# A change to a kernel

A Trainium2 kernel in raw Bass for eight cores. Each change is traced through the code before it is run; then its result is given, and at the end why.

## The inputs

From the reference program:

~~~python
kernel_name = 'mk_recurrent_d1_jaxref_1024_638c44'
def setup_inputs(seed: int = 0):
    np.random.seed(seed)
    _w = jnp.asarray
    def _L0_attn_setup():
        import jax, jax.numpy as jnp
        import numpy as np
        D_MODEL = 1024
        N_HEADS = 16
        def get_freqs(seq, n_dim):
            inv = 1.0 / 10000.0 ** (jnp.arange(0, n_dim, 2, dtype=jnp.float32) / n_dim)
            pos = jnp.arange(seq, dtype=jnp.float32)
            return pos[:, None] * inv[None, :]
        def rope(x, freq):
            xf = x.astype(jnp.float32)
            x1 = xf[..., 0::2]
            x2 = xf[..., 1::2]
            cos = jnp.cos(freq)[None, :, None, :]
            sin = jnp.sin(freq)[None, :, None, :]
            r1 = x1 * cos - x2 * sin
            r2 = x1 * sin + x2 * cos
            out = jnp.stack([r1, r2], axis=-1).reshape(x.shape)
            return out.astype(x.dtype)
        key = jax.random.key(seed)
        k1, k2, k3, k4, k5 = jax.random.split(key, 5)
        batch, seq = (2, 2048)
        x = jax.random.normal(k1, (batch, seq, D_MODEL), dtype=jnp.float16)
        scale = jnp.float16(0.02)
        qw = jax.random.normal(k2, (D_MODEL, D_MODEL), dtype=jnp.float16) * scale
        kw = jax.random.normal(k3, (D_MODEL, D_MODEL), dtype=jnp.float16) * scale
        vw = jax.random.normal(k4, (D_MODEL, D_MODEL), dtype=jnp.float16) * scale
        ow = jax.random.normal(k5, (D_MODEL, D_MODEL), dtype=jnp.float16) * scale
        return {'x': x, 'qw': qw, 'kw': kw, 'vw': vw, 'ow': ow}
    _L0_attn_in = _L0_attn_setup()
    def _L0_ffn_setup():
        import jax, jax.numpy as jnp
        import numpy as np
        K = 2
        key = jax.random.key(seed)
        k1, k2, k3, k4 = jax.random.split(key, 4)
        B, S, D, E, O = (4, 2048, 1024, 8, 1024)
        x = jax.random.normal(k1, (B, S, D), dtype=jnp.float32)
        Wg = jax.random.normal(k2, (E, D), dtype=jnp.float32) * 0.02
        We = jax.random.normal(k3, (E, O, D), dtype=jnp.float32) * (1.0 / np.sqrt(D))
        be = jax.random.normal(k4, (E, O), dtype=jnp.float32) * 0.01
        return {'x': x, 'Wg': Wg, 'We': We, 'be': be}
    _L0_ffn_in = _L0_ffn_setup()
    _d = {
        "L0_attn_x": _L0_attn_in["x"],
        "L0_attn_qw": _L0_attn_in["qw"],
        "L0_attn_kw": _L0_attn_in["kw"],
        "L0_attn_vw": _L0_attn_in["vw"],
        "L0_attn_ow": _L0_attn_in["ow"],
        "L0_ffn_Wg": _L0_ffn_in["Wg"],
        "L0_ffn_We": _L0_ffn_in["We"],
        "L0_ffn_be": _L0_ffn_in["be"],
    }
    _x0 = _d["L0_attn_x"]
    _d["L0_attn_x"] = jax.random.normal(jax.random.fold_in(jax.random.key(seed), 1), (16, 2048, 1024), dtype=_x0.dtype)
    del _x0
    return _d
~~~

## The kernel

This version passes the check below. Parts that the changes do not touch are left out, as marked.

~~~python
import contextlib
import numpy as np
import concourse.bass as bass
import concourse.mybir as mybir
from concourse.bass_utils import run_bass_kernel_spmd
F32 = mybir.dt.float32
F16 = mybir.dt.float16
I32 = mybir.dt.int32
ALU = mybir.AluOpType
AF = mybir.ActivationFunctionType
AX = mybir.AxisListType
NCORE = 8
D = 1024
S = 2048
NSEQ = 2
T = NSEQ * S
NT = T // 128
NTS = S // 128
NH = 16
HD = 64
NCH = 8
NE = 8
NQG = 4
NG = T // 512
NSLOT = T * 2 // 128 + NE - 1
NROW = NSLOT * 128
EPS16 = float(np.float16(1e-5))
NHP = NH // 2
VP = 192
XG = 4
NGRP = (NSLOT + XG - 1) // XG
SC = 1.0 / 32.0
YR = 8
GA = 5
POOL_ADDS = 28
FRONT_TO = 100
OUT_FROM = 270
RAW = 7
LAST_TILES = 4
MOE_LEAD = 2 * XG
LEAD_PAIRS = 14
LEAD_PART = 0.6
W_LATE = [2 * c + 1 for c in range(NCH)]
LATE_AT = {(i, 0, NCH - 1): x for i, x in enumerate((3, 5, 11, 13, 15))}
MOE_SPLIT = (NSLOT // XG - 1) * XG
QK = [(g, pr) for g in range(GA) for pr in range(8)]
for _lo in (0, 4):
    QK += [(g, pr) for g in range(GA, NG) for pr in range(_lo, _lo + 4)]
USE = [8 * i for i in range(GA)] + [8 * GA + 4 * i for i in range(6)]
USE_OF = [max(u for u in range(len(USE)) if USE[u] <= gp) for gp in range(64)]
USE_LAST = [(USE + [64])[u + 1] - 1 for u in range(len(USE))]
SCATTER = (list(range(8)) + list(range(14, 20)) + list(range(8, 14))
           + list(range(20, NT)))
GATE_ORDER = (0, 1, 2, 4, 5, 6, 3, 7)
TURNS = {}
GATES = {}
def _turn(slot, pos, t, gated=True):
    TURNS.setdefault((slot, pos), []).append((t, gated))
    if gated:
        nxt = (slot, pos + 1) if pos < 15 else (slot + 1, 0)
        GATES.setdefault(nxt, []).append(t)
for _i in range(4):
    _turn(0, 10 + _i, 4 + _i)
# ... lines 64 to 73 left out
SUMS = {(0, 10): 0, (0, 15): 1, (1, 5): 2, (1, 10): 3, (1, 15): 4, (2, 7): 5,
        (2, 11): 6}
SCALE = {(0, 8): (4, 5), (0, 9): (6, 7), (0, 14): (8, 9), (0, 15): (10, 11),
# ... lines 77 to 79 left out
PIECES = {}
# ... lines 81 to 84 left out
STAT_ORDER = (2, 4, 5, 6, 3, 7)
ROOT = {(0, 12): 2, (1, 1): 4, (1, 6): 5, (1, 11): 6, (2, 0): 3, (2, 5): 7}
RC = {t: t + 1 for t in range(4)}
# ... lines 88 to 90 left out
TURN_SEQ = [(t, True) for t in range(4)]
# ... lines 92 to 94 left out
SCALE_SEQ = [0, 1, 2, 3]
# ... lines 96 to 98 left out
SCALED = {t: i + 1 for i, t in enumerate(SCALE_SEQ)}
GATE_SEQ = [t for g in GATE_ORDER for t in range(4 * g, 4 * g + 4)]
def first_col(qg, kc):
    return max(0, kc - 4 * qg) * 128
VISITS = ([(hu, (0, 1, 2, 3)) for hu in range(NHP)]
          + [(hu, (0, 1, 2)) for hu in range(NHP, 2 * NHP)]
          + [(hu, (3,)) for hu in range(NHP, 2 * NHP)])
STEPS = []
UNITS = []
VLAST = []
for _v, (_hu, _qgs) in enumerate(VISITS):
    for _qg in _qgs:
        _u = len(UNITS)
        _n0 = len(STEPS)
        for _kc in range(4 * _qg + 4):
            STEPS.append((_u, _v, _hu, _qg, _kc))
        UNITS.append((_v, _hu, _qg, _n0, len(STEPS) - 1))
    VLAST.append(len(STEPS) - 1)
N = len(STEPS)
NI = N // 2
DIAG = {n: i for i, n in enumerate(
    n for n in range(N) if STEPS[n][4] >= 4 * STEPS[n][3])}
VFIRST = [0] + [n + 1 for n in VLAST[:-1]]
def make_plan():
    front = []
    for t in range(4 * (GA + 1), NT):
        front.append(("tr", (t,)))
    front += [("wm", (0,)), ("wm", (1,))]
    def v_atoms(g):
        return [("v", (t, half, c)) for t in range(4 * g, 4 * g + 4)
                for half in range(2) for c in range(NCH)]
    def qk_atoms(gps):
        return [("qk", (gp, ab, c)) for gp in gps for ab in range(2)
                for c in range(NCH)]
# ... lines 133 to 135 left out
    front += qk_atoms(range(8 * GA + 12, 64))
    front.append(("fdone", 0))
    def m_unit(j, half):
        return [("moe", (j, half, c)) for c in range(NCH)]
    def o_unit(j, half):
        return [("o", (j, half, c)) for c in range(NCH)]
# ... lines 142 to 144 left out
    moe += [m_unit(j, 0) for j in range(MOE_SPLIT, NSLOT)]
    moe.append([("half0", 0)])
    moe += [m_unit(j, 1) for j in range(MOE_SPLIT, NSLOT)]
    moe.append([("begin", 0)])
    outs = [o_unit(j, half) for j in range(NT) for half in range(2)]
    g_units = [("g", (j, half)) for j in range(NT) for half in range(2)]
# ... lines 151 to 156 left out
    def load(n):
        w = 512 - first_col(STEPS[n][3], STEPS[n][4])
        act = 2 * w * 0.00083 + 0.07
        pe = 3 * w * 0.00042 + 0.05
        return act, pe
    act, pe = [], []
    for i in range(NI):
        a0, p0 = load(2 * i)
        a1, p1 = load(2 * i + 1)
        tail = i >= 2 and STEPS[2 * i - 2][0] != STEPS[2 * i - 3][0]
        act.append(a0 + a1 + (1.7 if tail else 0.0))
        pe.append(p0 + p1)
    quota = [0.0] * NI
    def spread(lo_i, hi_i, n):
        lo, hi = 0.0, 20.0
        for _ in range(60):
            lam = (lo + hi) / 2
            got = sum(max(0.0, (lam * act[i] - pe[i]) / 0.216)
                      for i in range(lo_i, hi_i))
            lo, hi = (lam, hi) if got < n else (lo, lam)
        for i in range(lo_i, hi_i):
            quota[i] = max(0.0, (lo * act[i] - pe[i]) / 0.216)
# ... lines 179 to 201 left out
    def try_aload(i):
        nonlocal a_next
        while ("half0" in seen and a_next < NG
               and (a_next < 2 or o_done >= 4 * (a_next - 2) + 3)
               and tb_done >= lastu[a_next]):
            plan.append(("aload", a_next))
            a_at[a_next] = i
            a_next += 1
    def try_gather(i):
        nonlocal y_next
        while ("begin" in seen and y_next < NT
               and (y_next < YR or (o_done >= y_next - YR
                                    and f_next > min(y_next - YR, RAW - 1)))):
            plan.append(("gather", y_next))
            y_ok[y_next] = i + (8 + y_next if y_next < YR else 6)
            y_next += 1
    def put(i, atom):
        nonlocal o_done
        kind, j = atom
        plan.append((kind, j))
        if kind in ("half0", "begin"):
            seen[kind] = i
            try_aload(i)
            try_gather(i)
        if kind == "g" and j[1] == 1:
            gated.append([j[0], 0, i])
        if kind == "o" and j[1:] == (1, NCH - 1):
            o_done = j[0]
            try_aload(i)
            try_gather(i)
    def ready(unit, i):
        if unit[0][0] != "o":
            return True
        j = unit[0][1][0]
        if j // 4 not in a_at or a_at[j // 4] > i - 4:
            return False
        return j < RAW or (f_next >= RAW and zs_at.get(j, i) < i)
    def choose(i):
        nonlocal g_last
        a_g = (len(gated) < 4 and g_units
               and y_ok.get(g_units[0][1][0], i + 1) <= i)
        other = units and ready(units[0], i)
        if a_g and not (g_last and other):
            g_last = True
            return [g_units.pop(0)]
        g_last = False
        return units.pop(0) if other else None
    def act_ops(i, most):
        nonlocal f_next
        done = 0
        for x in list(gated):
            k, stage, at = x
            if stage == 3:
                if at < i:
                    plan.append(("zs", k))
                    zs_at[k] = i
                    gated.remove(x)
            elif at < i or stage > 0:
                while x[1] < 3 and done < most:
                    plan.append(("act", (k, x[1])))
                    x[1], x[2] = x[1] + 1, i
                    done += 1
        if f_next < RAW and zs_at.get(f_next, i) < i and o_done >= f_next:
            plan.append(("fin", f_next))
            f_next += 1
            try_gather(i)
    for i in range(NI + 1):
        if i < NI:
            plan.append(("S", i))
        if due_x is not None:
            plan.append(("tailx", due_x))
            due_x = None
        act_ops(i, 3 if len(gated) > 2 else 2)
        if i < NI:
            credit += quota[i]
        while credit >= 1.0 and (units or open_) and i < NI:
            if not open_:
                open_ = choose(i) or []
                if not open_:
                    break
            atom = open_.pop(0)
            put(i, atom)
            if atom[0] == "fdone":
# ... lines 285 to 288 left out
        if i < NI and 2 * i in DIAG:
            plan.append(("cau", i))
        if i >= 1:
            plan.append(("pv", i - 1))
            n1 = 2 * i - 1
            u, v = STEPS[n1][0], STEPS[n1][1]
            for (d, ub) in [x for x in due_b if x[0] <= i]:
                plan.append(("tailb", ub))
                tb_done = ub
            due_b = [x for x in due_b if x[0] > i]
            try_aload(i)
            if UNITS[u][4] == n1:
                plan.append(("taila", u))
                due_x = u
                due_b.append((i + 2, u))
                if VLAST[v] == n1 and v + 2 < len(VISITS):
                    plan.append(("load", v + 2))
    plan.append(("tailx", due_x))
    for (d, ub) in due_b:
        plan.append(("tailb", ub))
        tb_done = ub
    try_aload(NI)
    k = NI + 1
    while units or open_:
        open_ = open_ or choose(k) or []
        if not open_:
# ... lines 315 to 317 left out
            continue
        put(k, open_.pop(0))
    return plan
def unit_of(kind, j):
    if kind in ("v", "qk", "moe", "o"):
        return (kind, j[0], j[1])
    if kind in ("tr", "wm"):
        return (kind, j[0], 0)
    if kind == "g":
        return (kind, j[0], j[1])
    return None
PLAN = make_plan()
UID = {}
for _kind, _j in PLAN:
    _u = unit_of(_kind, _j)
    if _u is not None and _u not in UID:
        UID[_u] = len(UID)
MOE_N = {}
# ... lines 336 to 338 left out
def bank(*u):
    return UID[u] % 2, UID[u] // 2
def build_nc():
    nc = bass.Bass("TRN2", target_bir_lowering=False)
    x_h = nc.dram_tensor("x_c", [T, D], F16, kind="ExternalInput").ap()
    qw_h = nc.dram_tensor("qw", [D, D], F16, kind="ExternalInput").ap()
    kw_h = nc.dram_tensor("kw", [D, D], F16, kind="ExternalInput").ap()
    vw_h = nc.dram_tensor("vw", [D, D], F16, kind="ExternalInput").ap()
    ow_h = nc.dram_tensor("ow", [D, D], F16, kind="ExternalInput").ap()
    wg_h = nc.dram_tensor("wg", [NE, D], F32, kind="ExternalInput").ap()
    we_h = nc.dram_tensor("we", [16, 128, NE * 512], F32,
                          kind="ExternalInput").ap()
    be_h = nc.dram_tensor("be", [NE, D], F32, kind="ExternalInput").ap()
    rope_h = nc.dram_tensor("c_rope", [4, 128, 1536], F32,
                            kind="ExternalInput").ap()
    tri_h = nc.dram_tensor("c_tri", [128, 128], F16, kind="ExternalInput").ap()
    idn_h = nc.dram_tensor("c_idn", [128, 128], F16, kind="ExternalInput").ap()
    rc_h = nc.dram_tensor("c_rt", [128, 9 + NSLOT], F32,
                          kind="ExternalInput").ap()
    out_h = nc.dram_tensor("out_c", [T, D], F32, kind="ExternalOutput").ap()
    we16 = nc.dram_tensor("we16", [16, 128, NE * 512], F16,
                          kind="Internal").ap()
    q_sp = nc.dram_tensor("q_sp", [NSEQ, 4, 2, 128, S], F16,
                          kind="Internal").ap()
    k_sp = nc.dram_tensor("k_sp", [NSEQ, 4, 2, 128, S], F16,
                          kind="Internal").ap()
    v_sp = nc.dram_tensor("v_sp", [NSEQ, NHP, 128, NTS, VP], F16,
                          kind="Internal").ap()
    at_sp = nc.dram_tensor("at_sp", [NSEQ, D, S], F16, kind="Internal").ap()
    wmT_sp = nc.dram_tensor("wmT_sp", [NE, T], F16, kind="Internal").ap()
    xs_sp = nc.dram_tensor("xs_sp", [NROW, D], F16, kind="Internal").ap()
    sl_sp = nc.dram_tensor("sl_sp", [NROW, 8], F32, kind="Internal").ap()
    y_sp = nc.dram_tensor("y_sp", [NROW, D], F32, kind="Internal").ap()
    ctx = contextlib.ExitStack()
    with ctx:
        sbt = lambda name, shape, dt: ctx.enter_context(
            nc.sbuf_tensor(name, shape, dt))[:]
        AR = sbt("AR", [128, 102400], F16)
        ar0 = nc.sbuf_base - 204800
        def c16(off, cols):
            return AR[:, off // 2:off // 2 + cols]
        def c32(off, cols):
            return AR[:, off // 2:off // 2 + 2 * cols].bitcast(F32)
# ... lines 382 to 423 left out
        aT = [c16(32768 + 8192 * i, 4096) for i in range(2)]
        xt = [c16(106496 + 2048 * i, 1024) for i in range(4)]
        ot = [c32(114688 + 4096 * i, 1024) for i in range(3)]
        wmT2 = c16(139264, T)[0:8, :]
        raw = ([c32(16384 + 4096 * i, 1024) for i in range(4)]
# ... lines 429 to 466 left out
        PA = ctx.enter_context(nc.psum_tensor("PA", [128, 1024], F32))[:]
        PB = ctx.enter_context(nc.psum_tensor("PB", [128, 1024], F32))[:]
        PV2 = ctx.enter_context(nc.psum_tensor("PV2", [128, 1024], F32))[:]
        PC6 = ctx.enter_context(nc.psum_tensor("PC6", [128, 512], F32))[:]
        PC7 = ctx.enter_context(nc.psum_tensor("PC7", [128, 512], F32))[:]
# ... lines 472 to 474 left out
        one = lambda n: ctx.enter_context(nc.semaphore(n))
# ... lines 476 to 500 left out
        sxs, sys_, sy = ring("sxs", 2), ring("sys", 4), ring("sy", YR)
        s_fin = one("s_fin")
        saT, sxt, so = ring("saT", 2), ring("sxt", 4), ring("so", 3)
        s_sc, s_ex, s_cau, s_pv, s_pve = (one("s_sc"), one("s_ex"),
                                          one("s_cau"), one("s_pv"),
                                          one("s_pve"))
        s_ln, s_rb, s_att = one("s_ln"), one("s_rb"), one("s_att")
        s_cmb, s_sig, s_zs, s_ot = (one("s_cmb"), ring("s_sig", 3),
                                    one("s_zs"), one("s_ot"))
        s_mm, s_ev = ring("s_mm", 2), ring("s_ev", 2)
        d3 = lambda a: a.rearrange("q (t e) -> q t e", e=8)
# ... lines 512 to 517 left out
        def xnT_of(t):
            g = t // 4
            b = 2 if g == 6 else (0 if g == 7 else g % 2)
            return xnT[b].rearrange("p (c n) -> p c n", c=NCH)[
                :, :, (t % 4) * 128:(t % 4 + 1) * 128]
        def lhs_of(t, c):
            g = t // 4
            b = 2 if g == 6 else (0 if g == 7 else g % 2)
            return xnT[b][:, c * 512 + (t % 4) * 128:
                          c * 512 + (t % 4 + 1) * 128]
        def rhs_of(g, c):
            b = 2 if g == 6 else (0 if g == 7 else g % 2)
            return xnT[b][:, c * 512:(c + 1) * 512]
        def ev(e, *u):
            b, k = bank(*u)
            e.wait_ge(s_ev[b], k + 1)
        def sync_prog(e):
# ... lines 535 to 576 left out
            for kind, j in PLAN:
# ... lines 578 to 635 left out
                elif kind == "half0":
# ... lines 637 to 640 left out
                    for t in range(4):
                        e.dma_start(xt[t][:, :], x_h[rows(t), :]
                                    ).then_inc(sxt[t], 16)
                elif ((kind == "o" and j[1:] == (1, NCH - 1)
                       and j[0] >= RAW) or kind == "fin"):
                    t = j if kind == "fin" else j[0]
                    e.wait_ge(s_ot, t + 1)
                    e.dma_start(out_h[rows(t), :], ot[t % 3][:, :]
                                ).then_inc(so[t % 3], 16)
                    if t + 4 < NT:
                        e.dma_start(xt[t % 4][:, :], x_h[rows(t + 4), :]
                                    ).then_inc(sxt[t % 4], 16)
            for i in range(3):
                e.wait_ge(so[i], 16 * ((NT - i + 2) // 3))
        def load_x(e, g):
            e.dma_start(
                xn[:, 4 * g * D:4 * (g + 1) * D].rearrange(
                    "p (t d) -> p t d", t=4),
                x_h[512 * g:512 * (g + 1), :].rearrange(
                    "(t p) d -> p t d", p=128)).then_inc(sxg[g], 16)
        def load_tab(e, u):
            if u >= 2:
                e.wait_ge(s_add, USE_LAST[u - 2] + 1)
            e.dma_start(tab[u % 2][:, :], rope_h[QK[USE[u]][0] % 4, :, :]
                        ).then_inc(stab[u % 2], 16)
        def store_v(e, g):
            s, tg = g // 4, g % 4
            e.dma_start(
                v_sp[s, :, :, 4 * tg:4 * tg + 4, :].rearrange(
                    "h p t w -> p h (t w)"),
                vt.rearrange("q (h w) -> q h w", h=NHP)).then_inc(svs, 16)
        def store_qk(e, gp):
            g, pr = QK[gp]
            s, tg, jj = g // 4, g % 4, pr % 4
            sp = q_sp if pr < 4 else k_sp
            e.wait_ge(s_add, gp + 1)
            e.dma_start(
                sp[s, jj, :, :, tg * 512:(tg + 1) * 512
                   ].rearrange("r p n -> p r n"),
                stg[gp % 3].rearrange("p (r n) -> p r n", r=2)
            ).then_inc(sst[gp % 3], 16)
# ... lines 682 to 698 left out
        def load_xs(e, g):
            n = min(XG * 128, NROW - g * XG * 128)
            r0 = g * XG * 128
            e.dma_start(
                xsT[g % 2].rearrange("k (c n) -> k c n", c=NCH)[:, :, 0:n],
                xs_sp[r0:r0 + n, :], transpose=True).then_inc(sxs[g % 2], 16)
        def load_a(e, gi):
            b, s, tg = gi % 2, gi // 4, gi % 4
            last = max(u for u, un in enumerate(UNITS)
                       if un[1] // NHP == s and un[2] == tg)
            for p in range(2):
                e.wait_ge(sat[p], 16 * len(range(p, last + 1, 2)))
            if gi >= 2:
                ev(e, "o", 4 * (gi - 2) + 3, 0)
                ev(e, "o", 4 * (gi - 2) + 3, 1)
            e.dma_start(aT[b].rearrange("k (c q) -> k c q", c=NCH),
                        at_sp[s, :, tg * 512:(tg + 1) * 512].rearrange(
                            "(c k) q -> k c q", k=128)
                        ).then_inc(saT[b], 16)
        def gpsimd_prog(e):
# ... lines 719 to 722 left out
            def pool_add(gp):
                r2 = rot[gp % 2]
                if gp >= 3:
                    e.wait_ge(sst[gp % 3], 16 * (gp // 3))
                e.tensor_add(stg[gp % 3][:, :], r2[:, 0:1024],
                             r2[:, 1024:2048]).then_inc(s_add)
# ... lines 729 to 731 left out
                if gp == 2:
                    n = NSLOT - 64
                    e.dma_start(
                        xs_sp[64 * 128:NROW, :].rearrange(
                            "(i p) d -> p i d", p=128),
                        zer.unsqueeze(1).broadcast_to([128, n, D])
                    ).then_inc(szf, 16)
                    sl3 = sl_sp.rearrange("(p i) k -> p (i k)", p=128)
                    for h in range(2):
                        e.dma_start(sl3[:, 4 * NSLOT * h:4 * NSLOT * (h + 1)],
                                    zer.bitcast(F32)[:, 0:4 * NSLOT]
                                    ).then_inc(szd, 16)
                if gp >= 4 and gp % 3 == 1:
                    x = W_LATE[(gp - 4) // 3]
                    e.dma_start(we16[x, :, :], we_h[x, :, :],
                                max_dma_last_dim=4096).then_inc(scast, 16)
            bound = e.to_reg(NROW - 1)
            def zero_tails():
                e.wait_ge(s_zix, 1)
                for x in range(NE):
                    e.indirect_dma_start(
                        out=xs_sp[:, :],
                        out_offset=bass.IndirectOffsetOnAxis(
                            ap=zidx[:, x:x + 1], axis=0),
                        in_=zer[:, :], in_offset=None,
                        bounds_check=bound, oob_is_err=False
                    ).then_inc(szt, 16)
            e.wait_ge(s_pos, 1)
            e.wait_ge(szf, 16)
            for k, t in enumerate(SCATTER):
                for pi in (pos1i, pos2i):
                    e.indirect_dma_start(
                        out=xs_sp[:, :],
                        out_offset=bass.IndirectOffsetOnAxis(
                            ap=pi[:, t:t + 1], axis=0),
                        in_=xtile(t), in_offset=None,
                        bounds_check=bound, oob_is_err=False
                    ).then_inc(ssc[k // 4], 16)
                if k == 7:
                    zero_tails()
            def cast_in(x):
                e.dma_start(wcol[x][:, :], we_h[x, :, :],
                            max_dma_last_dim=4096).then_inc(swe2, 16)
            def gather(t):
                r = t % YR
                if t >= YR:
                    u = t - YR
                    if u < RAW:
                        e.wait_ge(s_fin, u + 1)
                    else:
                        ev(e, "o", u, 0)
                        ev(e, "o", u, 1)
                for pi, yb in ((pos1i, y1b), (pos2i, y2b)):
                    e.indirect_dma_start(
                        out=yb[r][:, :], out_offset=None, in_=y_sp[:, :],
                        in_offset=bass.IndirectOffsetOnAxis(
                            ap=pi[:, t:t + 1], axis=0),
                        bounds_check=bound, oob_is_err=False
                    ).then_inc(sy[r], 16)
            def send_weights(t):
                for q, wp in enumerate((w1p, w2p)):
                    e.indirect_dma_start(
                        out=sl_sp[:, :],
                        out_offset=bass.IndirectOffsetOnAxis(
                            ap=wp[:, t:t + 1], axis=0),
                        in_=meta[:, 2 * t + q:2 * t + q + 8],
                        in_offset=None,
                        bounds_check=bound, oob_is_err=False
                    ).then_inc(ssl[q], 16)
            def late_in(x):
                e.dma_start(wcol[x][:, :], we16[x, :, :]).then_inc(swe, 16)
            def residual(t):
                e.wait_ge(sxt[t % 4], 16 * (t // 4 + 1))
                e.tensor_add(ot[t % 3][:, :], ot[t % 3][:, :],
                             xt[t % 4][:, :]).then_inc(s_ot)
            for kind, j in PLAN:
                if kind == "qk" and j[1:] == (1, NCH - 1):
                    gp = j[0]
                    ev(e, "qk", gp, 0)
                    ev(e, "qk", gp, 1)
                    if 8 * GA < gp <= 8 * GA + 8:
                        for t in range(4 * (gp - 8 * GA - 1),
                                       4 * (gp - 8 * GA)):
                            send_weights(t)
                    if gp == 8 * GA:
                        e.wait_ge(ssc[5], 128)
                        e.wait_ge(s_tev, len(TURN_SEQ))
                        cast_in(0)
                        e.wait_ge(s_meta, 1)
                        e.wait_ge(szd, 32)
                    elif gp == 8 * GA + 2:
                        e.wait_ge(ssc[6], 128)
                        ev(e, "tr", 26, 0)
                        ev(e, "tr", 27, 0)
                        cast_in(2)
                    elif gp == 8 * GA + 4:
                        e.wait_ge(ssc[7], 128)
                        ev(e, "tr", 30, 0)
                        ev(e, "tr", 31, 0)
                        cast_in(4)
                    elif gp == 8 * GA + 8:
                        ev(e, "v", 31, 0)
                        ev(e, "v", 31, 1)
                        cast_in(6)
                        cast_in(8)
                    elif gp == 8 * GA + 11:
                        e.wait_ge(svs, 16 * NG)
                        cast_in(10)
                        cast_in(12)
                        cast_in(14)
                    elif gp == 8 * GA + 15:
                        e.wait_ge(scast, 128)
                        late_in(7)
                    elif gp == 8 * GA + 19:
                        late_in(9)
                elif kind == "fdone":
                    e.wait_ge(s_add, 64)
                    for i in range(3):
                        e.wait_ge(sst[i], 16 * len(range(i, 64, 3)))
                    late_in(1)
                elif kind == "moe" and j in LATE_AT:
                    ev(e, "moe", j[0], 0)
                    late_in(LATE_AT[j])
                elif kind == "half0":
                    ev(e, "moe", NSLOT - 1, 0)
                    e.dma_start(owS.rearrange("k (c n) -> k c n", c=NCH),
                                ow_h.rearrange("(c k) n -> k c n", k=128)
                                ).then_inc(sow, 16)
                elif kind == "begin":
                    ev(e, "moe", NSLOT - 1, 1)
                    for i in range(4):
                        e.wait_ge(sys_[i], 16 * len(range(i, 2 * NSLOT, 4)))
                elif kind == "aload":
                    load_a(e, j)
                elif kind == "gather":
                    gather(j)
                elif kind == "fin":
                    e.wait_ge(s_fin, j + 1)
                    residual(j)
                elif (kind == "o" and j[1:] == (1, NCH - 1)
                        and j[0] >= RAW):
                    ev(e, "o", j[0], 0)
                    ev(e, "o", j[0], 1)
                    residual(j[0])
        def vector_prog(e):
            e.memset(ones16[:, :], 1.0).then_inc(s_one)
            nb = [0]
            def bn(ins):
                ins.then_inc(s_bn)
                nb[0] += 1
            def tile_stats(t):
                for h in range(2):
                    o = 12 * (t % 4) + 6 * h
                    bn(e.bn_stats(bst[:, o:o + 6],
                                  xtile(t)[:, 512 * h:512 * h + 512]))
            def centre(lo, hi):
                e.wait_ge(s_bn, nb[0])
                for t in range(lo, hi):
                    o = 12 * (t % 4)
                    bn(e.bn_aggr(mv[:, 2 * t:2 * t + 2], bst[:, o:o + 12]))
                e.wait_ge(s_bn, nb[0])
                bn(e.tensor_copy(mvh[:, 2 * lo:2 * hi], mv[:, 2 * lo:2 * hi]))
                e.wait_ge(s_bn, nb[0])
                mk = mvh.rearrange("p (t k) -> p k t", k=2)[:, :, lo:hi]
                bn(e.tensor_scalar(mneg[:, lo:hi], mk[:, 0, :], -1.0, None,
                                   op0=ALU.mult))
                e.tensor_scalar(s16[:, lo:hi], mk[:, 1, :], EPS16, None,
                                op0=ALU.add).then_inc(s_s16)
                e.wait_ge(s_bn, nb[0])
                for t in range(lo, hi):
                    e.tensor_scalar(xtile(t), xtile(t), mneg[:, t:t + 1],
                                    None, op0=ALU.add).then_inc(s_xc)
            def invert(lo, hi):
                e.wait_ge(s_sqr, RC[lo])
                e.reciprocal(rcp[:, lo:hi], r16[:, lo:hi]).then_inc(s_rc)
            def pieces():
                for g in STAT_ORDER:
                    e.wait_ge(sxg[g], 16)
                    for t in range(4 * g, 4 * g + 4):
                        tile_stats(t)
                        yield
                    centre(4 * g, 4 * g + 4)
                    yield
                    invert(4 * g, 4 * g + 4)
            def gate_sum(q):
                g = GATE_ORDER[q]
                e.wait_ge(s_gate, 4 * (q + 1))
                e.tensor_reduce(
                    lgall[:, 32 * g:32 * g + 32].rearrange(
                        "p (t e) -> p t e", e=8),
                    PC7[:, 0:96].rearrange("p (t s e) -> p t e s", t=4, s=3),
                    axis=AX.X, op=ALU.add).then_inc(s_gev)
            def turned_by(gp, ab, PG):
                src = PG.unsqueeze(1).broadcast_to([128, 2, 512])
                tb = tab[USE_OF[gp] % 2].rearrange("p (k n) -> p k n", k=3)
                ro = rot[gp % 2][:, 1024 * ab:1024 * ab + 1024].rearrange(
                    "p (k n) -> p k n", k=2)
                return e.tensor_mul(ro, src, tb[:, 1 - ab:3 - ab, :])
            def new_use(gp):
                u = USE_OF[gp]
                if gp == USE[u]:
                    e.wait_ge(stab[u % 2], 16 * (u // 2 + 1))
                if gp >= 2:
                    e.wait_ge(s_add, gp - 1)
            def rope_add(gp):
                if gp >= 3:
                    e.wait_ge(sst[gp % 3], 16 * (gp // 3))
                if gp == POOL_ADDS:
                    e.wait_ge(s_add, POOL_ADDS)
                e.tensor_add(stg[gp % 3][:, :], rot[gp % 2][:, 0:1024],
                             rot[gp % 2][:, 1024:2048]).then_inc(s_add)
            def rope(gp):
                PG = PA if gp % 2 == 0 else PB
                new_use(gp)
                for ab in range(2):
                    e.wait_ge(s_qk, 2 * gp + ab + 1)
                    turned_by(gp, ab, PG[:, 512 * ab:512 * ab + 512]
                              ).then_inc(s_rope)
                if gp - 1 >= POOL_ADDS:
                    e.wait_ge(s_rope, 2 * gp)
                    rope_add(gp - 1)
# ... lines 953 to 976 left out
            def done(ins):
                ins.then_inc(s_rv)
                nv[0] += 1
# ... lines 980 to 997 left out
            def choose():
                e.wait_ge(s_gev, NG)
                e.wait_ge(srt, 16)
                top(lgall[:, :], oh1, v1a, edt)
                e.wait_ge(s_rv, nv[0])
                done(e.scalar_tensor_tensor(
                    l2a[:, :], oh1, -1e30, lgall[:, :], op0=ALU.mult,
                    op1=ALU.add))
                top(l2a[:, :], oh2, v2a, dent)
                e.wait_ge(s_rv, nv[0])
                e.tensor_sub(dst[:, :], v2a[:, :], v1a[:, :])
                e.tensor_add(msk16[:, :], oh1, oh2).then_inc(s_msk)
# ... lines 1010 to 1081 left out
                e.wait_ge(s_rv, nv[0])
                e.tensor_copy(eidx[0:1, 0:NSLOT], rts[0:1, 0:NSLOT]
                              ).then_inc(s_route)
            def weigh():
                e.wait_ge(s_edt, 1)
                e.tensor_scalar(dent[:, :], edt[:, :], 1.0, None, op0=ALU.add
                                ).then_inc(s_w)
                e.wait_ge(s_w, 1)
                e.reciprocal(w1t[:, :], dent[:, :]).then_inc(s_w)
                e.wait_ge(s_w, 2)
                e.tensor_mul(w2t[:, :], edt[:, :], w1t[:, :]).then_inc(s_w)
                e.tensor_copy(w116[:, :], w1t[:, :]).then_inc(s_w)
                e.wait_ge(s_w, 4)
                e.tensor_copy(w216[:, :], w2t[:, :]).then_inc(s_w)
                e.tensor_copy(w132[:, :], w116[:, :]).then_inc(s_w)
                e.wait_ge(s_w, 6)
                e.tensor_copy(w232[:, :], w216[:, :]).then_inc(s_w)
                e.tensor_tensor(d3(wm32[:, :]), d3(oh1), bc(w132[:, :]),
                                op=ALU.mult).then_inc(s_w)
                e.wait_ge(s_w, 8)
                e.tensor_tensor(d3(l2a[:, :]), d3(oh2), bc(w232[:, :]),
                                op=ALU.mult).then_inc(s_w)
                e.wait_ge(s_w, 9)
                e.tensor_add(wm16[:, :], wm32[:, :], l2a[:, :]
                             ).then_inc(s_wm)
                done(e.memset(meta[:, 2 * NT:2 * NT + 8], 0.0))
                mt = meta[:, 0:2 * NT].rearrange("p (t q) -> p t q", q=2)
                for q, (pi, wp, ww) in enumerate(((pos1i, w1p, w132),
                                                  (pos2i, w2p, w232))):
                    e.wait_ge(s_rv, nv[0])
                    done(e.tensor_copy(mt[:, :, q], ww[:, :]))
                    done(e.tensor_single_scalar(wp[:, :], pi[:, :], 7,
                                                op=ALU.logical_shift_right))
                    done(e.tensor_copy(w1t[:, :], pi[:, :]))
                    e.wait_ge(s_rv, nv[0])
                    done(e.tensor_copy(w2t[:, :], wp[:, :]))
                    done(e.tensor_scalar(w1t[:, :], w1t[:, :],
                                         float(NSLOT), None, op0=ALU.mult))
                    e.wait_ge(s_rv, nv[0])
                    done(e.scalar_tensor_tensor(
                        w1t[:, :], w2t[:, :], float(1 - 128 * NSLOT),
                        w1t[:, :], op0=ALU.mult, op1=ALU.add))
                    e.wait_ge(s_rv, nv[0])
                    if q == 0:
                        done(e.tensor_copy(wp[:, :], w1t[:, :]))
                    else:
                        e.tensor_copy(wp[:, :], w1t[:, :]).then_inc(s_meta)
            stat = pieces()
            for slot in range(GA):
                for p in range(16):
                    if p >= 8:
                        rope(8 * slot + p - 8)
                    if PIECES.get((slot, p)):
                        next(stat, None)
                    if (slot, p) in SUMS:
                        gate_sum(SUMS[(slot, p)])
                    if (slot, p) == (3, 1):
                        gate_sum(7)
                        choose()
                    elif (slot, p) == (3, 7):
                        place()
                    elif (slot, p) == (4, 1):
                        weigh()
            e.wait_ge(s_rope, 16 * GA)
            rope_add(8 * GA - 1)
            e.wait_ge(stri, 16)
            e.tensor_scalar(cap[:, :], tri[:, :], 65504.0, None,
                            op0=ALU.mult).then_inc(s_cap)
            for i in range(2, 4):
                e.wait_ge(ssc[i], 128)
            e.wait_ge(s_cap, 1)
            for kind, j in PLAN:
                if kind == "tr":
                    t = j[0]
                    b, k = bank("tr", t, 0)
                    e.wait_ge(s_mm[b], k + 1)
                    e.tensor_copy(xnT_of(t), (t6, t7)[b].rearrange(
                        "p (c n) -> p c n", c=NCH)).then_inc(s_ev[b])
                elif kind == "v" and j[2] == NCH - 1:
                    t, half = j[0], j[1]
                    b, k = bank("v", t, half)
                    if half == 0 and t % 4 == 0:
                        e.wait_ge(svs, 16 * (t // 4))
                    e.wait_ge(s_mm[b], k + 1)
                    e.tensor_copy(
                        vt5[:, 4 * half:4 * half + 4, t % 4, 0:3:2, :],
                        PCs[b].rearrange("q (h a d) -> q h a d", h=4, a=2)
                    ).then_inc(s_ev[b])
                elif kind == "qk" and j[2] == NCH - 1:
                    gp, ab = j[0], j[1]
                    b, k = bank("qk", gp, ab)
                    if ab == 0:
                        new_use(gp)
                    e.wait_ge(s_mm[b], k + 1)
                    turned_by(gp, ab, PCs[b]).then_inc(s_ev[b])
                    if ab == 1:
                        ev(e, "qk", gp, 0)
                        ev(e, "qk", gp, 1)
                        rope_add(gp)
                        if gp == 8 * GA + 13:
                            e.wait_ge(s_slot, 16)
                            e.tensor_copy(wsl[:, :], slt.rearrange(
                                "p (i k) -> p i k", k=8)[:, :, 0]
                                ).then_inc(s_wsl)
                elif kind == "wm":
                    hf = j[0]
                    b, k = bank("wm", hf, 0)
                    e.wait_ge(s_mm[b], k + 1)
                    e.tensor_copy(wmTs[:, 128 * hf:128 * hf + 128],
                                  (t6, t7)[b][:, 0:128]).then_inc(s_ev[b])
                elif kind == "taila":
                    ua, last = j % 2, UNITS[j][4]
                    e.wait_ge(s_pv, last + 1)
                    if j >= 2:
                        e.wait_ge(s_att, j - 1)
                    e.tensor_copy(at2[ua][0:64, :], PV2[0:64, 0:512])
                    e.tensor_copy(at2[ua][64:128, :], PV2[64:128, 512:1024]
                                  ).then_inc(s_pve)
                elif kind == "tailb":
                    ua = j % 2
                    e.wait_ge(s_pve, j + 1)
                    e.wait_ge(s_rb, j + 1)
                    if j >= 2:
                        e.wait_ge(sat[ua], 16 * (j // 2))
                    e.tensor_mul(att[ua][:, :], at2[ua][:, :], rb[:, :]
                                 ).then_inc(s_att)
                elif kind == "cau":
                    for n in (2 * j, 2 * j + 1):
                        w0 = first_col(STEPS[n][3], STEPS[n][4])
                        e.wait_ge(s_ex, n + 1)
                        eb = pair(expb[n % 4], w0, w0 + 128)
                        e.tensor_tensor(
                            eb, eb, cap.unsqueeze(1).broadcast_to(
                                [128, 2, 128]), op=ALU.min).then_inc(s_cau)
                elif kind == "moe" and j[2] == NCH - 1:
                    t, half = j[0], j[1]
                    b, k = bank("moe", t, half)
                    n = MOE_N[(t, half)]
                    if n == 0:
                        e.wait_ge(s_add, 64)
                        e.wait_ge(s_wsl, 1)
                    if n >= 4:
                        e.wait_ge(sys_[n % 4], 16 * (n // 4))
                    e.wait_ge(s_mm[b], k + 1)
                    e.tensor_scalar(ysb[n % 4][:, :], PCs[b][:, :],
                                    wsl[:, t:t + 1], None, op0=ALU.mult
                                    ).then_inc(s_ev[b])
                elif kind == "g":
                    t, half = j
                    b, k = bank("g", t, half)
                    r = t % YR
                    hs = slice(half * 512, half * 512 + 512)
                    if half == 0:
                        e.wait_ge(sy[r], 32 * (t // YR + 1))
                    e.wait_ge(s_mm[b], k + 1)
                    e.tensor_add(y1b[r][:, hs], PCs[b][:, :], y1b[r][:, hs]
                                 ).then_inc(s_ev[b])
                    if half == 1:
                        ev(e, "g", t, 0)
                        ev(e, "g", t, 1)
                        e.tensor_add(y1b[r][:, :], y1b[r][:, :],
                                     y2b[r][:, :]).then_inc(s_cmb)
                elif kind == "zs":
                    r = j % YR
                    e.wait_ge(s_sig[2], j + 1)
                    e.tensor_mul(y1b[r][:, :], y1b[r][:, :], y2b[r][:, :]
                                 ).then_inc(s_zs)
                elif kind == "o" and j[2] == NCH - 1:
                    t, half = j[0], j[1]
                    b, k = bank("o", t, half)
                    hs = slice(half * 512, half * 512 + 512)
                    if t < RAW:
                        e.wait_ge(s_mm[b], k + 1)
                        e.tensor_copy(raw[t][:, hs], PCs[b][:, :]
                                      ).then_inc(s_ev[b])
                        continue
                    if half == 0:
                        e.wait_ge(s_zs, t + 1)
                        e.wait_ge(so[t % 3], 16 * (t // 3))
                    e.wait_ge(s_mm[b], k + 1)
                    e.tensor_mul(ot[t % 3][:, hs], PCs[b][:, :],
                                 y1b[t % YR][:, hs]).then_inc(s_ev[b])
                elif kind == "fin":
                    e.wait_ge(s_zs, j + 1)
                    ev(e, "o", j, 0)
                    ev(e, "o", j, 1)
                    if j >= 3:
                        e.wait_ge(so[j % 3], 16 * (j // 3))
                    e.tensor_mul(ot[j % 3][:, :], raw[j][:, :],
                                 y1b[j][:, :]).then_inc(s_fin)
        def scalar_prog(e):
            XC = {t: i + 1 for i, t in enumerate(
                list(range(8)) + [t for g in STAT_ORDER
                                  for t in range(4 * g, 4 * g + 4)])}
            def root(lo, hi):
                e.wait_ge(s_s16, RC[lo])
                e.activation(r16[:, lo:hi], s16[:, lo:hi], AF.Sqrt
                             ).then_inc(s_sqr)
            def scale(t):
                e.wait_ge(s_xc, XC[t])
                e.wait_ge(s_rc, RC[t])
                e.activation(xtile(t), xtile(t), AF.Copy,
                             scale=rcp[:, t:t + 1]).then_inc(s_xn)
            ti = [0]
            def turned():
                t, gated = TURN_SEQ[ti[0]]
                ti[0] += 1
                e.wait_ge(s_tp, ti[0])
                src = t6.rearrange("p (c n) -> p c n", c=NCH)
                if t < 16 or not gated:
                    e.copy(xnT_of(t), src).then_inc(s_tev)
                else:
                    e.copy(pgb.rearrange("p (c n) -> p c n", c=NCH), src
                           ).then_inc(s_tev)
            def v_out(i):
                g, tt, half = i // 8, (i // 2) % 4, i % 2
                e.wait_ge(s_v, i + 1)
                if i == 0:
                    e.wait_ge(s_von, 1)
                if g >= 1 and i % 8 == 0:
                    e.wait_ge(svs, 16 * g)
                e.copy(vt5[:, 4 * half:4 * half + 4, tt, 0:3:2, :],
                       PV2[:, 512 * half:512 * half + 512].rearrange(
                           "q (h a d) -> q h a d", h=4, a=2)
                       ).then_inc(s_vev)
            e.wait_ge(s_one, 1)
            e.activation(warm[:, :], ones16[:, 0:4], AF.Sqrt)
            root(0, 1)
            scale(0)
            root(1, 2)
            turned()
            scale(1)
            root(2, 3)
            turned()
            v_out(0)
            v_out(1)
            scale(2)
            root(3, 4)
            turned()
            v_out(2)
            v_out(3)
            scale(3)
            turned()
            for i in range(4, 8):
                v_out(i)
            root(4, 8)
            e.wait_ge(s_wgp, 1)
            e.copy(wgT[:, :], t7[:, 0:192]).then_inc(s_wgt)
            for slot in range(GA):
                for p in range(16):
                    if p < 8 and slot > 0:
                        v_out(8 * slot + p)
                    for _ in TURNS.get((slot, p), []):
                        turned()
                    if (slot, p) in ROOT:
                        g = ROOT[(slot, p)]
                        root(4 * g, 4 * g + 4)
                    for t in SCALE.get((slot, p), ()):
                        scale(t)
                    if (slot, p) == (3, 8):
                        e.wait_ge(s_msk, 1)
                        e.activation(edt[:, :], dst[:, :], AF.Exp
                                     ).then_inc(s_edt)
            e.wait_ge(ssc[2], 128)
            for kind, j in PLAN:
                if kind == "S":
                    for n in (2 * j, 2 * j + 1):
                        u, v, hu, qg, kc = STEPS[n]
                        w0 = first_col(qg, kc)
                        PS = PA if n % 2 == 0 else PB
# ... lines 1352 to 1389 left out
        def tensor_prog(e):
            ti = [0]
            turn_no = {}
            def turn():
                t, gated = TURN_SEQ[ti[0]]
                ti[0] += 1
                turn_no[(t, gated)] = ti[0]
                e.wait_ge(s_xn, SCALED[t])
                if ti[0] >= 2:
                    e.wait_ge(s_tev, ti[0] - 1)
                for c in range(NCH):
                    mi = e.transpose(t6[:, c * 128:(c + 1) * 128],
                                     xtile(t)[:, c * 128:(c + 1) * 128],
                                     idn[:, :])
                mi.then_inc(s_tp)
# ... lines 1405 to 1418 left out
            def v_half(t, half):
                if t >= 1:
                    e.wait_ge(s_vev, 2 * t + half - 1)
                for c in range(NCH):
                    mi = e.matmul(
                        PV2[:, 512 * half:512 * half + 512], lhs_of(t, c),
                        vwS[:, c * D + 512 * half:c * D + 512 * half + 512],
                        start=(c == 0), stop=(c == NCH - 1))
                mi.then_inc(s_v)
            def qk_mm(gp, ab, c, out):
                g, pr = QK[gp]
                W = qwS if pr < 4 else kwS
                col = (2 * (pr % 4) + ab) * 128
                return e.matmul(
                    out, W[:, c * D + col:c * D + col + 128], rhs_of(g, c),
                    start=(c == 0), stop=(c == NCH - 1))
# ... lines 1435 to 1456 left out
            for slot in range(GA):
                for p in range(16):
                    if p < 8 and slot > 0:
                        v_half(4 * slot + p // 2, p % 2)
                    elif p >= 8:
# ... lines 1462 to 1467 left out
                        PG = PA if gp % 2 == 0 else PB
# ... lines 1469 to 1498 left out
            def unit(kind, a, half):
                b, k = bank(kind, a, half)
                if k > 0:
                    e.wait_ge(s_ev[b], k)
                elif b == 0:
                    e.wait_ge(s_tev, len(TURN_SEQ))
                else:
                    e.wait_ge(s_zix, 1)
                return b
            reg = rv = None
            for kind, j in PLAN:
                if kind == "S":
# ... lines 1511 to 1515 left out
                    for n in (2 * j, 2 * j + 1):
                        kc = STEPS[n][4]
                        w0 = first_col(qg, kc)
                        PS = PA if n % 2 == 0 else PB
# ... lines 1520 to 1531 left out
                        mi.then_inc(s_sc)
                elif kind == "pv":
                    for n in (2 * j, 2 * j + 1):
                        u, v, hu, qg, kc = STEPS[n]
# ... lines 1536 to 1658 left out
_CACHE = {}
def _constants():
# ... lines 1661 to 1664 left out
    fr = np.tile(inv, 4)[:, None] * pos[None, :]
# ... lines 1666 to 1677 left out
def kernel(L0_attn_x, L0_attn_qw, L0_attn_kw, L0_attn_vw, L0_attn_ow,
# ... lines 1679 to 1688 left out
    def split(w):
        return np.ascontiguousarray(
            w.reshape(D, 4, 4, 32, 2).transpose(0, 1, 4, 2, 3)).reshape(D, D)
# ... lines 1692 to 1697 left out
    for i in range(NCORE):
        in_maps.append({
            "x_c": np.ascontiguousarray(
                x[2 * i:2 * i + 2].reshape(T, D)),
# ... lines 1702 to 1708 left out
    return out.reshape(16, S, D).astype(np.float32, copy=False)
~~~

## The check

Each version is built for the chip and then run in the instruction-level simulator with its race detector on. The run must end, and the outputs must be finite and agree with the reference within bounds. A version can fail by a data race, a semaphore race, a deadlock, NaN or inf, wrong values, a read of memory that it has not written, or a refusal by the build. The simulator fills memory that was never written with NaN and refuses most reads of bytes that still belong to an earlier tile.

## Change 1, to the kernel above

~~~diff
--- before.py
+++ after.py
@@ -800,10 +800,6 @@
                     ).then_inc(ssl[q], 16)
             def late_in(x):
                 e.dma_start(wcol[x][:, :], we16[x, :, :]).then_inc(swe, 16)
-            def residual(t):
-                e.wait_ge(sxt[t % 4], 16 * (t // 4 + 1))
-                e.tensor_add(ot[t % 3][:, :], ot[t % 3][:, :],
-                             xt[t % 4][:, :]).then_inc(s_ot)
             for kind, j in PLAN:
                 if kind == "qk" and j[1:] == (1, NCH - 1):
                     gp = j[0]
@@ -865,14 +861,6 @@
                     load_a(e, j)
                 elif kind == "gather":
                     gather(j)
-                elif kind == "fin":
-                    e.wait_ge(s_fin, j + 1)
-                    residual(j)
-                elif (kind == "o" and j[1:] == (1, NCH - 1)
-                        and j[0] >= RAW):
-                    ev(e, "o", j[0], 0)
-                    ev(e, "o", j[0], 1)
-                    residual(j[0])
         def vector_prog(e):
             e.memset(ones16[:, :], 1.0).then_inc(s_one)
             nb = [0]
@@ -1150,7 +1138,17 @@
             for i in range(2, 4):
                 e.wait_ge(ssc[i], 128)
             e.wait_ge(s_cap, 1)
+            def residual(t):
+                if t >= RAW:
+                    ev(e, "o", t, 0)
+                    ev(e, "o", t, 1)
+                e.wait_ge(sxt[t % 4], 16 * (t // 4 + 1))
+                e.tensor_add(ot[t % 3][:, :], ot[t % 3][:, :],
+                             xt[t % 4][:, :]).then_inc(s_ot)
+            owed = []
             for kind, j in PLAN:
+                if owed and kind in ("pv", "zs", "fin", "S"):
+                    residual(owed.pop(0))
                 if kind == "tr":
                     t = j[0]
                     b, k = bank("tr", t, 0)
@@ -1261,6 +1259,10 @@
                     e.wait_ge(s_mm[b], k + 1)
                     e.tensor_mul(ot[t % 3][:, hs], PCs[b][:, :],
                                  y1b[t % YR][:, hs]).then_inc(s_ev[b])
+                    if half == 1:
+                        owed.append(t)
+                    elif owed:
+                        residual(owed.pop(0))
                 elif kind == "fin":
                     e.wait_ge(s_zs, j + 1)
                     ev(e, "o", j, 0)
@@ -1269,6 +1271,10 @@
                         e.wait_ge(so[j % 3], 16 * (j // 3))
                     e.tensor_mul(ot[j % 3][:, :], raw[j][:, :],
                                  y1b[j][:, :]).then_inc(s_fin)
+                    e.wait_ge(s_fin, j + 1)
+                    residual(j)
+            if owed:
+                residual(owed.pop(0))
         def scalar_prog(e):
             XC = {t: i + 1 for i, t in enumerate(
                 list(range(8)) + [t for g in STAT_ORDER
~~~

### Trace

1. The diff, in order.
 - gpsimd `residual`: the definition goes, with its wait on `sxt`, its add over `ot[t % 3]` and `xt[t % 4]`, and its increment of `s_ot`.
 - gpsimd PLAN loop: the `fin` and late `o` branches go, with their waits on `s_fin` and on `s_ev` through `ev`.
 - vector: a new `residual` with `ev` waits for `t >= RAW`, a list `owed`, and a pop at `pv`, `zs`, `fin` or `S`.
 - vector `o` branch: half 1 appends t; half 0 pops after its own multiply.
 - vector `fin` branch: waits `s_fin`, then runs `residual(j)`. After the loop one more pop is possible.
 No buffer, bank or semaphore is added.

2. Is the moved add legal on the Vector engine? Operands are `ot`, made by `c32` at 114688 + 4096*i, and `xt`, made by `c16` at 106496 + 2048*i. The output is float32 in SBUF, both inputs are SBUF from partition 0, and all are 1024 columns wide. The Trainium skill's page on scalar operands and state says stream elements are converted to fp32 on load, each by its dtype, so fp16 beside fp32 computes the same sum. Both inputs start in the same quadrant, so the page's hang clause for two SBUF inputs in different quadrants does not apply. This closes.

3. Are the names in place? `def residual(t)` and `owed = []` stand before the vector PLAN loop. `xt`, `ot`, `sxt`, `s_ot` and `ev` come from `build_nc`. The parameter t shadows the loop's t, so the loop's value is not disturbed. No gpsimd line still calls the removed function.

4. Is each tile's residual issued once and in order? For t = 0..6 the `o` branch reaches `continue` when `t < RAW`, so nothing is appended; `fin` 0..6 each call `residual(j)`. `put` and `ready` let an `o` unit with j >= 7 run only when `f_next >= RAW`, so all seven `fin` entries come first. For t = 7: half 0 multiplies with `owed` empty, half 1 appends 7. Then either a `pv`, `S` or `zs` pops it, or half 0 of tile 8 does. A middle tile, 18, is appended at (18, 1) and popped at the latest in (19, 0). At most one entry is held, because the halves alternate within `outs`. For t = 31 the pop is at a later `zs`-type entry or in `if owed: residual(owed.pop(0))` after the loop. That makes 32 increments of `s_ot` in rising t, which is what `e.wait_ge(s_ot, t + 1)` on sync counts.

5. Does the add see finished multiplies? The skill's Vector page warns that the engine's own drain does not make a read after write safe, so program order alone is not enough. For `fin`, the multiply ends in `.then_inc(s_fin)` and the next line is `e.wait_ge(s_fin, j + 1)`. For t >= 7 both halves increment `s_ev[b]`, and `residual` calls `ev(e, "o", t, 0)` and `ev(e, "o", t, 1)`. `ev` waits for `k + 1` on the unit's own bank. When the pop is late, as in (19, 0), the count may already be higher, which satisfies the wait while still implying the older increment. Both halves are therefore complete before the add.

6. Could `ot` be overwritten before its store? Half 0 of t = 10 writes slot 1 after `so[1] >= 48`; earlier tiles in the slot are 1, 4 and 7, three stores of 16. So tile 7's store has landed, and that store waited for `s_ot >= 8`, which comes after tile 7's add. In the `elif owed` pop, (t+1, 0) writes slot (t+1) % 3 while the add uses slot t % 3, so they are disjoint. For `fin` 3 the line `e.wait_ge(so[j % 3], 16 * (j // 3))` asks 16, tile 0's store.

7. Could `xt` be read early or reloaded early? Residual 0 waits `sxt[0] >= 16`, from the first four loads at `half0`; residual 9 waits `sxt[1] >= 48`, loads of tiles 1, 5 and 9; residual 31 waits `sxt[3] >= 128`, eight loads. The load of tile t + 4 is issued on sync after `s_ot >= t + 1`, and that increment is attached to the add that read the slot. There is never a second load in flight in one slot.

8. Does the deferred add form a cycle with sync? At `o` (t, 1) sync blocks on `s_ot >= t + 1` until vector reaches the pop. The vector entries in between must not need anything sync issues later. In the attention part each loop trip ends its atoms with `cau` and then `pv`, so only `cau`, `g` or `o` half 0 can lie between; `tailb`, which waits `sat`, is planned after `pv` and so after the pop. `cau` waits `s_ex` for steps whose `S` is earlier. `g` waits `sy`, filled by gpsimd, and `s_mm`. Half 0 of t + 1 waits `so[(t+1) % 3] >= 16*((t+1) // 3)`, satisfied by the store of tile t - 2, already earlier on sync: for t = 8, tile 9 asks 48 on slot 0, tiles 0, 3 and 6. Its `s_zs >= t + 2` was planned earlier by `ready`. No edge points forward to the blocked store.

9. What of the end of the plan? No atoms are placed at i = NI, since the loop demands `i < NI`, so the closing `tailb` entries find `owed` empty. In the final loop, `o`, `g`, `act` and `zs` alternate; a `zs` pops before its own `s_sig` wait, and half 0 pops after its multiply. Part of that loop and scalar's branches are left out; the printed waits show no demand on `s_ot` outside sync.

10. Which order did the removed gpsimd waits give to others? `gather(t)` rewrites `y1b[r]` and `y2b[r]`, and still waits for itself: tile 8 on `s_fin >= 1`, tile 15 on both halves of `o` 7. Each of these follows `zs` through `s_zs`, so the last reads of both buffers are complete. The new add reads neither buffer. `load_a` keeps its `sat` waits and its `ev` on tile 4(gi-2)+3. Neither relied on the removed add. gpsimd now reaches gathers sooner, with every reuse guarded.

11. Weighing: the riskiest new access is the vector add over `ot[t % 3]` shortly after the multiplies that fill it, closed by the two `ev` calls and by the `s_fin` wait. The next is the late pop while sync holds at `s_ot`, closed by the store of tile t - 2 being all that half 0 of t + 1 needs. Arithmetic is unchanged. No fault was met in the printed lines; the remaining doubt lies in the left-out sync and plan lines. The forecast is that the version passes.

Verdict before the run: it passes the check (chance of passing: 91 in 100).

### Result

The version passed the check. It also gave the right result on a Trainium2 chip.

## Why change 1 passed

A near version failed with a data race:

~~~text
RaceCondition: Single-core race (core 0)
READ(AR) without proper synchronization with prior op WRITE(AR) which is DVE instruction #1201, but this READ is only synchronized with DVE instructions through #1200. The current op is SDMA packets on HWDGE queue of SP (qSPDynamicHW) engines 0,1,2,3,4,5,6,7,8,9,10,11,12,13,14,15 (#586 on engine 0).
Prior Instruction I-2870 : DVE TensorTensor out=[dt.float32@AR_set+29696:[[51200, 128], [1, 1024]]] in=[dt.float32@AR_set+29696:[[51200, 128], [1, 1024]], dt.float16@AR_set+56320:[[102400, 128], [1, 1024]]] op=AluOpType.add  update:S[s_ot]++1
[cut]
~~~

From that version to this one:

~~~diff
--- before.py
+++ after.py
@@ -1149,5 +1149,5 @@
             for kind, j in PLAN:
                 if owed and kind in ("pv", "zs", "fin", "S"):
-                    residual(owed.pop())
+                    residual(owed.pop(0))
                 if kind == "tr":
                     t = j[0]
@@ -1262,4 +1262,6 @@
                     if half == 1:
                         owed.append(t)
+                    elif owed:
+                        residual(owed.pop(0))
                 elif kind == "fin":
                     e.wait_ge(s_zs, j + 1)
@@ -1273,5 +1275,5 @@
                     residual(j)
             if owed:
-                residual(owed.pop())
+                residual(owed.pop(0))
         def scalar_prog(e):
             XC = {t: i + 1 for i, t in enumerate(
~~~

The fragile point is that sync recognises a finished tile only by count: `e.wait_ge(s_ot, t + 1)` guards the store of `ot[t % 3]`, so the adds must increment `s_ot` in rising t. That rule comes from the code.

Two `o` tiles can be emitted with no `pv`, `zs`, `fin` or `S` between them. The lines `elif owed: residual(owed.pop(0))` issue the older add at half 0 of the next tile, before half 1 appends again. The list then holds at most one entry and the order is fixed; `pop(0)` would also keep it with two.

The near version lacked that branch and used `owed.pop()`, so with two tiles owed the newer add went first. Its message fits. The unsynchronised write is a Vector add with `update:S[s_ot]++1`. Its output at float32 element 29696 is byte 118784, which is `ot[1]`; its fp16 input at element 56320 is byte 112640, which is `xt[3]`. Tiles 7, 19 and 31 match both.

The SP DMA was covered only through #1200, while the add it needed was #1201. Likely #1200 was the next tile's add, supplying the count that the store of tile 7 or 19 awaited; the message does not name #1200 or the tile.

The trace in hindsight. Step 2 credits the hang clause for two SBUF inputs to the page on scalar operands and state; it stands on the Vector engine page. Step 4 decided it: the half-0 pop keeps "at most one entry" in `owed`, so the 32 increments of `s_ot` rise with t. Recounted and right: `so[1] >= 48` before tile 10, `sxt` 16, 48 and 128 for tiles 0, 9 and 31, and 48 on slot 0 for tile 9. Step 9 rested partly on left-out lines of the final planning loop and of the scalar program; the simulator pass settles its doubt about a cycle there for the simulator, and the separate chip run gave the right result.

To carry over. When work is deferred through a list and a consumer identifies it by a semaphore count alone, check how many entries the list can hold and that they are issued in the order the count assumes.
